# Cross-attention followed by a top-2 mixture of eight experts

A Trainium2 kernel in raw Bass, and a series of changes to it. Each change is traced through the code, then its result is given.

The kernel normalises 1,024 tokens, attends over 256 keys plus one last key per batch, routes each token to two of eight experts and runs the experts over 23 tiles of 128 slots. Sync and Pool move most of the data, PE multiplies into eight PSUM banks, and the scalar and vector engines evacuate the banks and do elementwise work. To form the slot list, the vector queue builds `in_tile` and `at_slot`, Pool builds `row_in_tile`, and PE multiplies them into `bank[5]`, from which `slot_row` follows. Pool gathers each tile's table rows through six buffers and scatters the outputs of the first 21 tiles into `planes`; the last two tiles are added by PE onto banks 4 and 6. Explicit semaphores carry the order between the queues, and `own` makes Pool or the vector queue wait for its own instruction.

## The inputs

The reference program's inputs, by name, type and shape:

~~~text
x: float32 [32, 32, 128]
ctx_1024: float32 [32, 257, 128]
L0_xattn_wq: float32 [128, 128]
L0_xattn_bq: float32 [128]
L0_xattn_wk: float32 [128, 128]
L0_xattn_bk: float32 [128]
L0_xattn_wv: float32 [128, 128]
L0_xattn_bv: float32 [128]
L0_xattn_wo: float32 [128, 128]
L0_xattn_bo: float32 [128]
L0_attn_WA: float32 [128, 128]
L0_attn_WB: float32 [128, 128]
L0_attn_WAf: float32 [128, 128]
L0_attn_WBf: float32 [128, 128]
L0_attn_w1: float32 [1, 128]
L0_attn_w2: float32 [1, 128]
L0_attn_b: float32 [1]
L0_attn_Wc: float32 [1, 128]
L0_ffn_gate_kernel: float32 [128, 8]
L0_ffn_w0: float32 [8, 128, 512]
L0_ffn_w1: float32 [8, 128, 512]
L0_ffn_wo: float32 [8, 512, 128]
~~~

## The kernel

This version passes the check below. Parts that the changes do not touch are left out, as marked.

~~~python
from contextlib import ExitStack
import concourse.bass as bass
from concourse import mybir
F32 = mybir.dt.float32
F32R = mybir.dt.float32r
BF16 = mybir.dt.bfloat16
I32 = mybir.dt.int32
U32 = mybir.dt.uint32
ALU = mybir.AluOpType
ACT = mybir.ActivationFunctionType
AX = mybir.AxisListType
B, SQ, D = 32, 32, 128
SKV = 257
KEYS = 256
H, HD = 16, 8
G, J = 4, 4
TOK = B * SQ
NT = TOK // 128
BPT = 128 // SQ
E, F, FC = 8, 512, 4
HALF = TOK // 2
HT = NT // 2
TOPK = 2
SLOT_TILES = (TOPK * TOK + E * 127) // 128
SLOT_BUFS = 6
Y_BUFS = 4
LATE = 2
STORED = SLOT_TILES - LATE
TABLE_ROWS = TOPK * TOK
ROW = D + 2
EPS = 1e-5
Q_SCALE = float(HD) ** -0.5
W_Q, W_K, W_V, W_O, W_B, W_BF = (slice(n * D, (n + 1) * D) for n in range(6))
V_BQ, V_BK, V_BV, V_W1, V_W2, V_B = (slice(n, n + 1) for n in range(6))
KV_BUFS, CTX_BUFS = 4, 3
HEAD_GROUPS = ((0, 1), (1, 4), (4, 6), (6, 8))
LATE_TILES = (4, 8)
def build(nc, x, ctx_keys, ctx_last, weights, vectors, rows, gate, w01, wo, out):
    with ExitStack() as stack:
        def sb(name, shape, dt=F32):
            return stack.enter_context(nc.sbuf_tensor(name, shape, dt))
        def sem(name):
            return stack.enter_context(nc.semaphore(name))
# ... lines 44 to 101 left out
        square = sb("square", [128, E, E])
        n_tiles = sb("n_tiles", [128, E])
        first_tile = sb("first_tile", [128, E])
        end_tile = sb("end_tile", [128, E])
        slot = sb("slot", [128, NT, E])
        slot_of = sb("slot_of", [128, TOPK, NT])
        slot_at = sb("slot_at", [128, TOPK, NT], U32)
        slot_tile = sb("slot_tile", [128, TOPK, NT], U32)
        slot_in_tile = sb("slot_in_tile", [128, TOPK, NT], U32)
        row_back = sb("row_back", [128, 2, TOPK, NT])
        slot_nos = sb("slot_nos", [128, 128])
        in_tile = sb("in_tile", [128, TOPK, NT, SLOT_TILES])
        row_in_tile = sb("row_in_tile", [128, 2, TOPK * NT, SLOT_TILES], BF16)
        at_slot = sb("at_slot", [128, TOPK * NT, 128], BF16)
        slot_row = sb("slot_row", [128, SLOT_TILES], U32)
        tile_after = sb("tile_after", [1, SLOT_TILES, E])
        tile_expert_f = sb("tile_expert_f", [1, SLOT_TILES])
        tile_expert = sb("tile_expert", [1, SLOT_TILES], I32)
        rows_tok = sb("rows_tok", [128, NT, TOPK, ROW])
        empty_row = sb("empty_row", [128, ROW])
        w01_sb = sb("w01_sb", [128, E, 2, F])
        wo_sb = sb("wo_sb", [128, E, FC, D])
        table_loader = sb("table_loader", [128, 1])
# ... lines 125 to 138 left out
        planes = nc.dram_tensor("planes", (TOPK * TOK, D), F32).ap()
        table = nc.dram_tensor("table", (TABLE_ROWS + 1, ROW), F32).ap()
        bank = [stack.enter_context(nc.psum_tensor(f"bank{n}", [128, 512], F32)) for n in range(8)]
# ... lines 142 to 144 left out
        o_bank = bank[7]
        x_in = [sem(f"x_in{n}") for n in range(2)]
        w_in, vec_in, row_in, gate_in, last_in = (
            sem(n) for n in ("w_in", "vec_in", "row_in", "gate_in", "last_in"))
        ctx_in = [sem(f"ctx_in{n}") for n in range(CTX_BUFS)]
        expert_in, table_stored = sem("expert_in"), sem("table_stored")
        slot_in = [sem(f"slot_in{n}") for n in range(SLOT_BUFS)]
        y_stored = [sem(f"y_stored{n}") for n in range(Y_BUFS)]
        plane_in = [sem(f"plane_in{n}") for n in range(2 * TOPK)]
        planes_added, sum_ready, out_done = sem("planes_added"), sem("sum_ready"), sem("out_done")
        kv_done, kv_ready, kv_bias_ready, k_last_ready, qbd_ready = (
            sem(n) for n in ("kv_done", "kv_ready", "kv_bias_ready", "k_last_ready", "qbd_ready"))
        scores_done, max_ready, probs_ready, pt_done, pt0_ready, pt1_ready = (
            sem(n) for n in ("scores_done", "max_ready", "probs_ready", "pt_done", "pt0_ready", "pt1_ready"))
        last_kept, pv_done, o_masked_ready, o_half_ready, o_added = (
            sem(n) for n in ("last_kept", "pv_done", "o_masked_ready", "o_half_ready", "o_added"))
        masks_ready, scales_ready, scale_rows_ready, spread_done, spread_read, att_ready = (
            sem(n) for n in ("masks_ready", "scales_ready", "scale_rows_ready", "spread_done", "spread_read", "att_ready"))
        slot_turned, slot_ft_ready, gate_half_done, up_half_done, silu_ready, hid_ready = (
# ... lines 164 to 193 left out
        def tile(t):
            return slice(t * 128, (t + 1) * 128)
        def half(n):
            return slice(n * HALF, (n + 1) * HALF)
        def half_tiles(n):
            return slice(n * HT, (n + 1) * HT)
        def half_batches(n):
            return slice(n * B // 2, (n + 1) * B // 2)
        def mixed(n, t):
            return bank[(6, 4)[n] + t // 2][:, (D + 1) * (t % 2):(D + 1) * (t % 2 + 1)]
        def y_stores(s):
            return 16 * (s // Y_BUFS + 1)
        def late_step(b):
            i = LATE_TILES[0] + (b - 1) // 2
            if b < 1 or i >= LATE_TILES[1]:
                return None, None
            return ("turn", "queries")[(b - 1) % 2], i
        def slot_loads(s):
            return 16 * (s // SLOT_BUFS + 1)
        @block.sync
        def _(sp):
            sp.dma_start(x_tok[:, 0, :], x[tile(0), :]).then_inc(x_in[0], 16)
            sp.dma_start(vec_sb[:], vectors).then_inc(vec_in, 16)
            sp.dma_start(x_tok[:, 1:NT, :], x[128:TOK, :].rearrange("(t p) d -> p t d", p=128)).then_inc(x_in[1], 16)
            sp.dma_start(ctx_sb[0][:, 1:BPT, :], ctx_keys[:, 1:BPT, :]).then_inc(ctx_in[0], 16)
            for i in range(1, CTX_BUFS):
                sp.dma_start(ctx_sb[i][:], ctx_keys[:, BPT * i:BPT * (i + 1), :]).then_inc(ctx_in[i], 16)
            sp.dma_start(row_sb[:], rows.partition_broadcast(128)).then_inc(row_in, 16)
            sp.dma_start(gate_sb[:], gate).then_inc(gate_in, 16)
            sp.wait_ge(empty_ready, 1)
            sp.dma_start(table[TABLE_ROWS:TABLE_ROWS + 1, :], empty_row[0:1, :]).then_inc(table_stored, 16)
            sp.wait_ge(zero_ready, 1)
            sp.dma_start(w01_sb[:, 0, :, :], w01[0]).then_inc(expert_in, 16)
            sp.dma_start(wo_sb[:, 0, :, :], wo[0]).then_inc(expert_in, 16)
            for i in range(1, B // BPT):
                if i >= CTX_BUFS:
                    sp.wait_ge(kv_done, BPT * (i - CTX_BUFS + 1))
                    sp.dma_start(ctx_sb[i % CTX_BUFS][:], ctx_keys[:, BPT * i:BPT * (i + 1), :]
                                 ).then_inc(ctx_in[i % CTX_BUFS], 16)
                sp.dma_start(w01_sb[:, i, :, :], w01[i]).then_inc(expert_in, 16)
                sp.dma_start(wo_sb[:, i, :, :], wo[i]).then_inc(expert_in, 16)
            for c in range(TOPK):
                sp.dma_start(planes[TOK * c:TOK * (c + 1), :].rearrange("(p t) d -> p t d", t=NT),
                             zero_rows[:].unsqueeze(1).to_broadcast([128, NT, D])).then_inc(planes_cleared, 16)
            for c in range(TOPK):
                if c == 1:
                    sp.wait_ge(twin_ready, 2)
                sp.wait_ge(top_w_ready, c + 1)
                sp.dma_start(table[TOK * c:TOK * (c + 1), :].rearrange("(t p) r -> p t r", p=128),
                             rows_tok[:, :, c, :]).then_inc(table_stored, 16)
            for s in range(STORED - Y_BUFS, STORED):
                sp.wait_ge(y_stored[s % Y_BUFS], y_stores(s))
            for n in range(2):
                for c in range(TOPK):
                    sp.dma_start(planes_sb[c][:, half_tiles(n), :],
                                 planes[TOK * c:TOK * (c + 1), :].rearrange("(p t) d -> p t d", t=NT)[:, half_tiles(n), :]
                                 ).then_inc(plane_in[TOPK * n + c], 16)
            for n in range(2):
                sp.wait_ge(sum_ready, n + 1)
                sp.dma_start(out[half(n), :].rearrange("(t p) d -> p t d", p=128), out_sb[:, half_tiles(n), :]
                             ).then_inc(out_done, 16)
            sp.wait_ge(out_done, 16 * 2)
        @block.gpsimd
        def _(pool):
            steps = [0]
            def own(ins):
                steps[0] += 1
                ins.then_inc(pool_step, 1)
                pool.wait_ge(pool_step, steps[0])
            def inverse_roots(nth):
                pool.wait_ge(var_ready, 2 * nth - 1)
                first = slice(0, HT)
                own(pool.tensor_tensor(rstd[:, first], var_eps[:, first], minus_half[:, first], ALU.pow))
                pool.tensor_tensor(shift[:], minus_mean[:], rstd[:, first], ALU.mult).then_inc(shift_ready, 1)
                pool.wait_ge(var_ready, 2 * nth)
                second = slice(HT, NT)
                pool.tensor_tensor(rstd[:, second], var_eps[:, second], minus_half[:, second], ALU.pow
                                   ).then_inc(rstd_ready, 1)
            def head_inverse_roots(n):
                pool.wait_ge(head_var, n + 1)
                t = slice(*HEAD_GROUPS[n])
                if n >= 2:
                    own(pool.tensor_tensor(rstd[:, t], var_eps[:, t], minus_half[:, t], ALU.pow))
                else:
                    own(pool.tensor_tensor(rstd[:, t], var_eps[:, t], minus_half[:, t], ALU.pow))
                    pool.tensor_tensor(shift[:, t], minus_mean[:, t], rstd[:, t], ALU.mult).then_inc(head_shift, 1)
            def late_normalise(i):
                pool.tensor_scalar(norm_tok[:, i, :], x_tok[:, i, :], mean_var[:, i, 0:1], rstd[:, i:i + 1],
                                   ALU.subtract, ALU.mult).then_inc(late_normed, 1)
            own(pool.memset(minus_half[:], -0.5))
            own(pool.memset(ident[:], 0.0))
            pool.affine_select(out=ident[:], in_=ident[:], compare_op=ALU.not_equal, fill=1.0, base=0,
                               pattern=[[-1, 128]], channel_multiplier=1).then_inc(consts_ready, 1)
            own(pool.memset(head_block[:], 1.0))
            own(pool.affine_select(out=head_block[:], in_=head_block[:], compare_op=ALU.is_ge, fill=0.0,
                                   base=0, pattern=[[-HD, H]], channel_multiplier=1))
            pool.affine_select(out=head_block[:], in_=head_block[:], compare_op=ALU.is_ge, fill=0.0,
                               base=HD - 1, pattern=[[HD, H]], channel_multiplier=-1).then_inc(blocks_ready, 1)
            head_inverse_roots(0)
            head_inverse_roots(1)
            def expert_constants():
# ... lines 295 to 297 left out
                pool.affine_select(out=head_rows[:], in_=head_rows[:], compare_op=ALU.is_ge, fill=0.0,
                                   base=SQ - 1, pattern=[[SQ, J], [0, HD]], channel_multiplier=-1).then_inc(blocks_ready, 1)
                pool.iota(expert_no[:], [[1, E]], base=0, channel_multiplier=0,
                          allow_small_or_imprecise_dtypes=True).then_inc(consts_ready, 1)
                pool.memset(zero_rows[:], 0.0).then_inc(zero_ready, 1)
                own(pool.memset(empty_row[:], 0.0))
                pool.memset(empty_row[:, D + 1:ROW], float(TOPK * TOK)).then_inc(empty_ready, 1)
                pool.iota(rows_tok[:, :, :, D + 1], [[1, NT], [TOK, TOPK]], base=0, channel_multiplier=NT,
                          allow_small_or_imprecise_dtypes=True).then_inc(consts_ready, 1)
                pool.iota(token_no[:], [[1, NT], [NT, 128]], base=0, channel_multiplier=0,
                          allow_small_or_imprecise_dtypes=True).then_inc(token_no_ready, 1)
                pool.iota(tile_starts[:], [[128, E]], base=0, channel_multiplier=0,
                          allow_small_or_imprecise_dtypes=True).then_inc(consts_ready, 1)
                pool.iota(tile_no[:], [[1, SLOT_TILES]], base=0, channel_multiplier=0,
                          allow_small_or_imprecise_dtypes=True).then_inc(consts_ready, 1)
                pool.iota(row_back[:, 0, :, :], [[-TOK, TOPK], [-128, NT]], base=TABLE_ROWS - 128, channel_multiplier=0,
                          allow_small_or_imprecise_dtypes=True)
                pool.iota(row_back[:, 1, :, :], [[0, TOPK], [0, NT]], base=128, channel_multiplier=-1,
                          allow_small_or_imprecise_dtypes=True).then_inc(consts_ready, 1)
                pool.iota(slot_nos[:], [[1, 128]], base=0, channel_multiplier=0,
                          allow_small_or_imprecise_dtypes=True).then_inc(consts_ready, 1)
                pool.memset(ones[:], 1.0).then_inc(consts_ready, 1)
                own(pool.memset(before[:], 1.0))
                own(pool.memset(expert_before[:], 1.0))
                pool.affine_select(out=before[:], in_=before[:], compare_op=ALU.is_gt, fill=0.0, base=0,
                                   pattern=[[1, 128]], channel_multiplier=-1).then_inc(consts_ready, 1)
                pool.affine_select(out=expert_before[:], in_=expert_before[:], compare_op=ALU.is_gt, fill=0.0,
                                   base=0, pattern=[[1, E], [-1, E]], channel_multiplier=0).then_inc(consts_ready, 1)
            def gate_columns(m):
                pool.wait_ge(vec_in, 16)
                if m < 2:
                    pool.tensor_copy(turn_gate[m][:, 0:D], ident[:])
                    pool.tensor_copy(turn_gate[m][:, D:D + 1], vec_sb[:, (V_W1, V_W2)[m]]).then_inc(turn_gate_ready, 1)
                else:
                    pool.memset(turn_gate[2][:, D:D + 1], 0.0)
                    pool.tensor_scalar(turn_gate[2][:, 0:D], ident[:], -1.0, None, ALU.mult).then_inc(turn_gate_ready, 1)
            def residual(i):
                pool.wait_ge(row_in, 16)
                pool.wait_ge(x_in[min(i, 1)], 16)
                pool.tensor_tensor(x1_tok[:, i, :], x_tok[:, i, :], row_sb[:, 0, :], ALU.add).then_inc(xbo_ready, 1)
            def last_key(b):
                if b >= KV_BUFS:
                    pool.wait_ge(scores_done, G * (b - KV_BUFS + 1))
                pool.tensor_copy(kv_sb[b % KV_BUFS][:, 0, KEYS:SKV], k_last[:, b:b + 1]).then_inc(k_last_ready, 1)
            def queries(i):
                if i >= 2:
                    pool.wait_ge(scores_done, G * BPT * (i - 1))
                if i < LATE_TILES[0]:
                    pool.wait_ge(head_q_ready, 1)
                else:
                    pool.wait_ge(late_q_ready, i - LATE_TILES[0] + 1)
                shape = [128, BPT, J, SQ]
                pool.tensor_tensor(qbd_sb[i % 2][:],
                                   q_ft[:, tile(i)].rearrange("p (k q) -> p k q", q=SQ).unsqueeze(2).to_broadcast(shape),
                                   head_mask[:].unsqueeze(1).unsqueeze(3).to_broadcast(shape), ALU.mult
                                   ).then_inc(qbd_ready, 1)
            def keep_last(b):
                pool.wait_ge(probs_ready, G * (b + 1))
                pool.tensor_copy(sum_last[:, 1, b, :], p_sb[b % 2][:, :, KEYS]).then_inc(last_kept, 1)
            def add_heads(b):
                pool.wait_ge(o_masked_ready, b + 1)
                m, h = o_masked[b % 2], o_half[b % 2]
                pool.tensor_tensor(h[:], m[:, 0:2, :], m[:, 2:4, :], ALU.add).then_inc(o_half_ready, 1)
                pool.wait_ge(o_half_ready, b + 1)
                pool.tensor_tensor(o_ft[:, SQ * b:SQ * (b + 1)], h[:, 0, :], h[:, 1, :], ALU.add).then_inc(o_added, 1)
            def spread_scales(i):
                pool.wait_ge(scales_ready, i + 1)
                if i >= 1:
                    pool.wait_ge(spread_done, i)
                shape = [128, 2 * BPT * G, SQ]
                pool.tensor_tensor(scale_rows[:].rearrange("p s k g q -> p (s k g) q"),
                                   scales[:].rearrange("p s n -> p (s n)").unsqueeze(2).to_broadcast(shape),
                                   query_ident[:].unsqueeze(1).to_broadcast(shape), ALU.mult).then_inc(scale_rows_ready, 1)
            pool.wait_ge(kl_ready, 1)
            last_key(0)
            last_key(1)
            expert_constants()
            pool.wait_ge(masks_ready, 2)
            for b in range(B + 2):
                if b + 2 < B:
                    last_key(b + 2)
                if 1 <= b <= B:
                    keep_last(b - 1)
                if b % BPT == 1 and b + BPT < B:
                    queries(b // BPT + 1)
                if b >= 2:
                    add_heads(b - 2)
                if b % BPT == 1 and b > BPT:
                    spread_scales(b // BPT - 1)
                if b in (0, 3):
                    head_inverse_roots(2 + b // 3)
                if b < 2 * (NT - LATE_TILES[0]) and b % 2 == 0:
                    late_normalise(LATE_TILES[0] + b // 2)
                if b % BPT == 2 and 2 <= b // BPT < 5:
                    gate_columns(b // BPT - 2)
                if b % BPT in (0, 3) and 2 <= b // BPT < 6:
                    residual(2 * (b // BPT - 2) + b % BPT // 3)
# ... lines 395 to 401 left out
            for n in range(2):
                t = half_tiles(n)
                pool.tensor_tensor(u_x1[:, t, :], norm_tok[:, t, :], x1_tok[:, t, :], ALU.add).then_inc(u_x1_ready, 1)
            inverse_roots(2)
            for n in range(2):
                t = half_tiles(n)
                pool.wait_ge(normed[n], 2)
                pool.tensor_copy(rows_tok[:, t, 1, 0:D], rows_tok[:, t, 0, 0:D]).then_inc(twin_ready, 1)
            def gather(s):
                pool.indirect_dma_start(slot_sb[s % SLOT_BUFS][:], None, table,
                                        bass.IndirectOffsetOnAxis(slot_row[:, s:s + 1], 0)
                                        ).then_inc(slot_in[s % SLOT_BUFS], 16)
            pool.wait_ge(in_tile_ready, 1)
            ne = [128, TOPK, NT, SLOT_TILES]
            for part in range(2):
                pool.tensor_tensor(row_in_tile[:, part, :, :].rearrange("p (c t) s -> p c t s", c=TOPK), in_tile[:],
                                   row_back[:, part, :, :].unsqueeze(3).to_broadcast(ne), ALU.mult
                                   ).then_inc(row_in_tile_ready, 1)
            pool.wait_ge(table_stored, 16 * (TOPK + 1))
            pool.wait_ge(slot_row_ready, 1)
            for s in range(SLOT_BUFS):
                gather(s)
            last_row = pool.to_reg(TOPK * TOK - 1)
            pool.wait_ge(planes_cleared, 16 * TOPK)
            for s in range(STORED):
                pool.wait_ge(y_ready, s + 1)
                pool.indirect_dma_start(
                    planes, bass.IndirectOffsetOnAxis(y_row[s % Y_BUFS][:], 0), y_sb[s % Y_BUFS][:], None,
                    bounds_check=last_row, oob_is_err=False).then_inc(y_stored[s % Y_BUFS], 16)
                if s + SLOT_BUFS < SLOT_TILES:
                    pool.wait_ge(slot_turned, s + 1)
                    pool.wait_ge(meta_kept, s + 1)
                    gather(s + SLOT_BUFS)
            for n in range(2):
                t = half_tiles(n)
                for c in range(TOPK):
                    pool.wait_ge(plane_in[TOPK * n + c], 16)
                pool.tensor_tensor(planes_sb[1][:, t, :], planes_sb[0][:, t, :], planes_sb[1][:, t, :], ALU.add
                                   ).then_inc(planes_added, 1)
        @block.scalar
        def _(act):
            def normalise(nth, src, dst):
                act.wait_ge(shift_ready, nth)
                for t in range(HT):
                    last = act.activation(dst[:, t, :], src[:, t, :], ACT.Identity, scale=rstd[:, t:t + 1],
                                          bias=shift[:, t:t + 1])
                last.then_inc(normed[0], 1)
            def features(nth, src_bank):
                act.wait_ge(norm_turned, 2 * nth - 1)
                act.activation(norm_ft[:, half(0)], src_bank[:], ACT.Copy).then_inc(norm_ft_ready[0], 1)
# ... lines 452 to 456 left out
            def head_normalise(n):
                act.wait_ge(head_shift, n + 1)
                for t in range(*HEAD_GROUPS[n]):
                    last = act.activation(norm_tok[:, t, :], x_tok[:, t, :], ACT.Identity, scale=rstd[:, t:t + 1],
                                          bias=shift[:, t:t + 1])
                last.then_inc(head_normed[n], 1)
            def head_features(n, src):
                act.wait_ge(head_turned, n + 1)
                t = slice(128 * HEAD_GROUPS[n][0], 128 * HEAD_GROUPS[n][1])
                act.activation(norm_ft[:, t], src, ACT.Copy).then_inc(head_ft_ready, 1)
# ... lines 467 to 472 left out
            def softmax(b):
                if b >= 2:
                    act.wait_ge(pt_done, 2 * (b - 1))
                    act.wait_ge(last_kept, b - 1)
                for g in range(G):
                    act.wait_ge(max_ready, G * b + g + 1)
                    act.activation(p_sb[b % 2][:, g, :], s_bank[g][:, 0:SKV], ACT.Exp, bias=neg_max[b % 2][:, g:g + 1],
                                   accum_out=sum_last[:, 0, b, g:g + 1]).then_inc(probs_ready, 1)
            def turned(b):
                for t in range(2):
                    act.wait_ge(pt_done, 2 * b + t + 1)
                    if b >= 2:
                        act.wait_ge(pv_done, b - 1)
                    act.activation(pt_sb[b % 2][:, t, :], pt_bank[t][:], ACT.Copy).then_inc((pt0_ready, pt1_ready)[t], 1)
# ... lines 487 to 514 left out
            def slot_features(s):
                act.wait_ge(slot_turned, s + 1)
                if s >= 2:
                    act.wait_ge(up_half_done, s - 1)
                act.activation(slot_ft[s % 2][:], bank[7][:, 0:128], ACT.Copy).then_inc(slot_ft_ready, 1)
            def gate_weights(s):
                expert = act.value_load(tile_expert[0:1, s:s + 1], min_val=0, max_val=E - 1)
                if s >= 2:
                    act.wait_ge(gate_half_done, s - 1)
                act.activation(w01_now[s % 2][:, 0, :], w01_sb[:, bass.ds(expert, 1), 0, :].rearrange("p e f -> p (e f)"),
                               ACT.Copy).then_inc(gate_w_ready, 1)
# ... lines 526 to 529 left out
            for s in range(SLOT_TILES):
                if s + 1 < SLOT_TILES:
                    slot_features(s + 1)
                act.wait_ge(gate_half_done, s + 1)
                if s >= 2:
                    act.wait_ge(hid_ready, s - 1)
                act.activation(silu_sb[s % 2][:], bank[s % 2][:], ACT.Silu).then_inc(silu_ready, 1)
                if s + 1 < SLOT_TILES:
                    gate_weights(s + 1)
        @block.tensor
        def _(pe):
            def keep_clock_up(products, free_bank):
                for _ in range(products):
                    pe.matmul(free_bank[:], ident[:], w_sb[:, 0:512], start=True, stop=True)
            def turn(nth, n, src, dst):
                pe.wait_ge(normed[n], nth)
                for t in range(HT):
                    last = pe.transpose(dst[:, tile(t)], src[:, HT * n + t, :], ident[:])
                last.then_inc(norm_turned, 1)
            def keep_warm(products):
                for _ in range(products):
                    pe.matmul(bank[3][:, 0:128], ident[:], ident[:], start=True, stop=True)
            def head_turn(n, dst):
                pe.wait_ge(head_normed[n], 1)
                first = HEAD_GROUPS[n][0]
                for t in range(*HEAD_GROUPS[n]):
                    last = pe.transpose(dst[:, tile(t - first)], norm_tok[:, t, :], ident[:])
                last.then_inc(head_turned, 1)
            def head_queries(n, dst):
                pe.wait_ge(head_ft_ready, n + 1)
                t = slice(128 * HEAD_GROUPS[n][0], 128 * HEAD_GROUPS[n][1])
                pe.matmul(dst, w_sb[:, W_Q], norm_ft[:, t], start=True, stop=True).then_inc(head_q_done, 1)
            def keys_values(b):
                if b >= 1:
# ... lines 564 to 575 left out
            def scores(b):
# ... lines 577 to 582 left out
                for g in range(G):
# ... lines 584 to 586 left out
                    pe.matmul(s_bank[g][:, 0:SKV], qbd_sb[b // BPT % 2][rows, b % BPT, :, :].rearrange("p j q -> p (j q)"),
                              kv_sb[b % KV_BUFS][rows, 0, :], start=True, stop=True).then_inc(scores_done, 1)
            def turn_probs(b):
                pe.wait_ge(probs_ready, G * (b + 1))
                for t in range(2):
                    if b >= 1:
                        pe.wait_ge((pt0_ready, pt1_ready)[t], b)
                    for g in range(G):
                        last = pe.transpose(pt_bank[t][:, tile(g)], p_sb[b % 2][:, g, tile(t)], ident[:])
                    last.then_inc(pt_done, 1)
            def spread(i):
                pe.wait_ge(scale_rows_ready, i + 1)
                for g in range(G):
                    last = pe.matmul(o_bank[SQ * g:SQ * (g + 1), 128:128 + 2 * 128], head_rows[:].rearrange("p j d -> p (j d)"),
                                     scale_rows[:, :, :, g, :], start=True, stop=True)
                last.then_inc(spread_done, 1)
# ... lines 603 to 651 left out
            def output_product(n):
                pe.wait_ge(att_ready, HT * (n + 1))
                for t in range(HT):
                    last = pe.matmul(bank[2 + n][:, tile(t)], att_ft[:, tile(HT * n + t)], w_sb[:, W_O],
                                     start=True, stop=True)
                last.then_inc(wo_done, 1)
# ... lines 658 to 664 left out
            for n in range(2):
                pe.wait_ge(norm_ft_ready[n], 1)
                for m in range(2):
                    pe.matmul(bank[2 * m + n][:], w_sb[:, (W_B, W_BF)[m]], norm_ft[:, half(n)],
                              start=True, stop=True).then_inc(mix_done, 1)
            pe.wait_ge(turn_gate_ready, 3)
            for n in range(2):
# ... lines 672 to 695 left out
                                 stop=(t == NT - 1))
            last.then_inc(ranks_done, 1)
            pe.matmul(bank[6][:, 0:NT * E], before[:], chosen[:].rearrange("p t e -> p (t e)"),
                      start=True, stop=False, skip_group_check=True)
            for t in range(1, NT):
                last = pe.matmul(bank[6][:, t * E:NT * E], ones[:],
                                 chosen[:, 0:NT - t, :].rearrange("p t e -> p (t e)"),
                                 start=False, stop=(t == NT - 1), skip_group_check=True)
            last.then_inc(ranks_done, 1)
            pe.wait_ge(row_in_tile_ready, 2)
            for n in range(TOPK * NT):
                if n % NT == 0:
                    pe.wait_ge(at_slot_ready, n // NT + 1)
                for part in range(2):
                    last = pe.matmul(bank[5][:, 0:SLOT_TILES], at_slot[:, n, :], row_in_tile[:, part, n, :],
                                     start=(n == 0 and part == 0), stop=(n == TOPK * NT - 1 and part == 1))
            last.then_inc(slot_row_done, 1)
            for n in range(2):
                pe.matmul(bank[(4, 6)[n]][:], ident[:], x2_tok[:, half_tiles(n), :].rearrange("p t d -> p (t d)"),
                          start=True, stop=False, skip_group_check=True)
            def turn_slots(s):
                pe.wait_ge(slot_in[s % SLOT_BUFS], slot_loads(s))
                if s >= 1:
                    pe.wait_ge(slot_ft_ready, s)
                pe.transpose(bank[7][:, 0:128], slot_sb[s % SLOT_BUFS][:, 0:D], ident[:]).then_inc(slot_turned, 1)
            def half_hidden(s, m):
                if m == 0:
# ... lines 723 to 730 left out
            def project(s):
                pe.wait_ge(hid_ready, s + 1)
                if s >= 1:
                    pe.wait_ge(y_ready, s)
                for c in range(FC):
                    last = pe.matmul(bank[5][:, 0:D], hid_ft[s % 2][:, c, :],
                                     wo_sb[:, bass.ds(expert[s], 1), c, :].rearrange("p e d -> p (e d)"),
                                     start=(c == 0), stop=(c == FC - 1))
                last.then_inc(y_done, 1)
            def spread_late(s):
                pe.wait_ge(late_at_ready, s - STORED + 1)
                pe.wait_ge(y_ready, s + 1)
                for n in range(2):
                    for t in range(HT):
                        last = pe.matmul(bank[(4, 6)[n]][:, tile(t)], late_at[s - STORED][:, HT * n + t, :],
                                         y_sb[s % Y_BUFS][:], start=False, stop=(s == SLOT_TILES - 1), skip_group_check=True)
                    last.then_inc(late_spread, 1)
            pe.wait_ge(tile_expert_ready, 1)
            pe.wait_ge(expert_in, 32 * E)
            expert = {}
            def load_expert(s):
                expert[s] = pe.value_load(tile_expert[0:1, s:s + 1], min_val=0, max_val=E - 1)
            load_expert(0)
            turn_slots(0)
            for s in range(SLOT_TILES):
# ... lines 756 to 758 left out
                if s + 1 < SLOT_TILES:
                    turn_slots(s + 1)
                half_hidden(s, 1)
                if s >= 1:
                    project(s - 1)
                if s > STORED:
                    spread_late(s - 1)
            project(SLOT_TILES - 1)
            spread_late(SLOT_TILES - 1)
        @block.vector
        def _(dve):
            steps = [0]
            def own(ins):
                steps[0] += 1
                ins.then_inc(dve_step, 1)
                dve.wait_ge(dve_step, steps[0])
            def statistics(n, src):
                for t in range(HT * n, HT * (n + 1)):
                    last = dve.bn_stats(stats[:, t, :], src[:, t, :])
# ... lines 778 to 785 left out
            def normalise(nth, src, dst):
                dve.wait_ge(rstd_ready, nth)
                for t in range(HT, NT):
                    last = dve.tensor_scalar(dst[:, t, :], src[:, t, :], mean_var[:, t, 0:1],
                                             rstd[:, t:t + 1], ALU.subtract, ALU.mult)
                last.then_inc(normed[1], 1)
            def features(nth, src_bank):
                dve.wait_ge(norm_turned, 2 * nth)
                dve.tensor_copy(norm_ft[:, half(1)], src_bank[:]).then_inc(norm_ft_ready[1], 1)
            def head_statistics(n):
# ... lines 796 to 804 left out
                if n < 2:
                    dve.tensor_scalar(minus_mean[:, t], mean_var[:, t, 0], -1.0, None, ALU.mult)
                dve.tensor_scalar(var_eps[:, t], mean_var[:, t, 1], EPS, None, ALU.add).then_inc(head_var, 1)
            def first_queries(batches):
                dve.wait_ge(vec_in, 16)
# ... lines 810 to 812 left out
                for k in batches:
                    dve.scalar_tensor_tensor(
                        out=qbd_sb[0][:, k, :, :], in0=pt_bank[1][:, SQ * k:SQ * (k + 1)].unsqueeze(1).to_broadcast(shape),
                        scalar=vec_sb[:, V_BQ], in1=scaled_mask[:].unsqueeze(2).to_broadcast(shape),
                        op0=ALU.add, op1=ALU.mult).then_inc(first_q_ready, 1)
            def head_query_rows():
                dve.wait_ge(head_q_done, 2)
                dve.tensor_scalar(q_ft[:, 128:512], o_bank[:, 0:384], vec_sb[:, V_BQ], Q_SCALE, ALU.add, ALU.mult
                                  ).then_inc(head_q_ready, 1)
# ... lines 822 to 844 left out
            def keys_values(b):
                dve.wait_ge(kv_done, b + 1)
                if b >= KV_BUFS:
                    dve.wait_ge(pv_done, b - KV_BUFS + 1)
                dve.tensor_tensor(kv_sb[b % KV_BUFS][:, :, 0:KEYS], kv_bank[:].rearrange("p (s k) -> p s k", s=2), kv_bias[:],
                                  ALU.add).then_inc(kv_ready, 1)
# ... lines 851 to 873 left out
            def scale_last(i):
                dve.wait_ge(spread_done, i + 1)
                dve.wait_ge(kl_ready, 1)
                shape = [128, BPT, SQ]
                dve.tensor_tensor(last_part[:].rearrange("p (k q) -> p k q", q=SQ),
                                  o_bank[:, 256:384].rearrange("p (k q) -> p k q", q=SQ),
                                  v_last[:, BPT * i:BPT * (i + 1)].unsqueeze(2).to_broadcast(shape), ALU.mult)
            def scale_keys(i):
                dve.wait_ge(o_added, BPT * (i + 1))
                dve.tensor_tensor(keys_part[:], o_bank[:, 128:256], o_ft[:, tile(i)], ALU.mult).then_inc(spread_read, 1)
            def finish_tile(i):
                dve.wait_ge(spread_read, i + 1)
                dve.scalar_tensor_tensor(out=att_ft[:, tile(i)], in0=last_part[:], scalar=vec_sb[:, V_BV],
                                         in1=keys_part[:], op0=ALU.add, op1=ALU.add).then_inc(att_ready, 1)
# ... lines 888 to 949 left out
            own(last)
            dve.tensor_tensor(chosen[:], pick[:, 0, :, :], pick[:, 1, :, :], ALU.add).then_inc(chosen_ready, 1)
            ee = [128, E, E]
            dve.wait_ge(ranks_done, 1)
# ... lines 954 to 964 left out
            own(last)
            own(dve.tensor_reduce(slot_of[:], pick[:], AX.X, ALU.add))
            own(dve.tensor_copy(slot_at[:], slot_of[:]))
            dve.tensor_scalar(slot_tile[:], slot_at[:], 7, None, ALU.logical_shift_right)
            own(dve.tensor_scalar(slot_in_tile[:], slot_at[:], 127, None, ALU.bitwise_and))
            ne = [128, TOPK, NT, SLOT_TILES]
            dve.tensor_tensor(in_tile[:], slot_tile[:].unsqueeze(3).to_broadcast(ne),
                              tile_no[:].unsqueeze(1).unsqueeze(1).to_broadcast(ne), ALU.is_equal).then_inc(in_tile_ready, 1)
            for c in range(TOPK):
                shape = [128, NT, 128]
                dve.tensor_tensor(at_slot[:, NT * c:NT * (c + 1), :], slot_in_tile[:, c, :].unsqueeze(2).to_broadcast(shape),
                                  slot_nos[:].unsqueeze(1).to_broadcast(shape), ALU.is_equal).then_inc(at_slot_ready, 1)
            dve.wait_ge(slot_row_done, 1)
            dve.tensor_scalar(slot_row[:], bank[5][:, 0:SLOT_TILES], -1.0, float(TABLE_ROWS), ALU.mult, ALU.add
                              ).then_inc(slot_row_ready, 1)
            se = [1, SLOT_TILES, E]
            own(dve.tensor_tensor(end_tile[:], first_tile[:], n_tiles[:], ALU.add))
            own(dve.tensor_tensor(tile_after[:], tile_no[0:1, 0:SLOT_TILES].unsqueeze(2).to_broadcast(se),
                                  end_tile[0:1, :].unsqueeze(1).to_broadcast(se), ALU.is_ge))
            own(dve.tensor_reduce(tile_expert_f[:], tile_after[:], AX.X, ALU.add))
            dve.tensor_scalar(tile_expert[:], tile_expert_f[:], float(E - 1), None, ALU.min
                              ).then_inc(tile_expert_ready, 1)
            def keep_meta(s):
                dve.wait_ge(slot_in[s % SLOT_BUFS], slot_loads(s))
                dve.tensor_copy(slot_meta[:, s, :], slot_sb[s % SLOT_BUFS][:, D:ROW]).then_inc(meta_kept, 1)
            def up_weights(s):
                expert = dve.value_load(tile_expert[0:1, s:s + 1], min_val=0, max_val=E - 1)
                if s >= 2:
                    dve.wait_ge(up_half_done, s - 1)
                dve.tensor_copy(w01_now[s % 2][:, 1, :], w01_sb[:, bass.ds(expert, 1), 1, :].rearrange("p e f -> p (e f)")
                                ).then_inc(up_w_ready, 1)
            def place_late(s):
                n = s - STORED
                dve.wait_ge(meta_kept, s + 1)
                own(dve.tensor_scalar(late_token[n][:], slot_meta[:, s, 1:2], float(TOK), -float(TOK), ALU.is_ge, ALU.mult))
                own(dve.tensor_tensor(late_token[n][:], late_token[n][:], slot_meta[:, s, 1:2], ALU.add))
                dve.wait_ge(token_no_ready, 1)
                dve.tensor_scalar(late_at[n][:], token_no[:], late_token[n][:], None, ALU.is_equal).then_inc(late_at_ready, 1)
            def weigh_output(s):
                dve.wait_ge(y_done, s + 1)
                dve.wait_ge(meta_kept, s + 1)
                if s >= Y_BUFS:
                    dve.wait_ge(y_stored[s % Y_BUFS], y_stores(s - Y_BUFS))
                if s < STORED:
                    dve.tensor_copy(y_row[s % Y_BUFS][:], slot_meta[:, s, 1:2])
                dve.tensor_scalar(y_sb[s % Y_BUFS][:], bank[5][:, 0:D], slot_meta[:, s, 0:1], None,
                                  ALU.mult).then_inc(y_ready, 1)
            dve.wait_ge(expert_in, 32 * E)
            dve.wait_ge(tile_expert_ready, 1)
            up_weights(0)
            keep_meta(0)
            for s in range(SLOT_TILES):
# ... lines 1017 to 1022 left out
                    dve.wait_ge(y_done, s - 1)
                dve.tensor_tensor(hid_ft[s % 2][:].rearrange("p c r -> p (c r)"), silu_sb[s % 2][:], bank[2 + s % 2][:],
                                  ALU.mult).then_inc(hid_ready, 1)
                if s >= 1:
                    weigh_output(s - 1)
                if STORED <= s + 1 < SLOT_TILES:
                    place_late(s + 1)
            weigh_output(SLOT_TILES - 1)
            for n in range(2):
                dve.wait_ge(late_spread, 2 * (LATE - 1) + n + 1)
                dve.wait_ge(planes_added, n + 1)
                dve.tensor_tensor(out_sb[:, half_tiles(n), :].rearrange("p t d -> p (t d)"), bank[(4, 6)[n]][:],
                                  planes_sb[1][:, half_tiles(n), :].rearrange("p t d -> p (t d)"), ALU.add
                                  ).then_inc(sum_ready, 1)
def kernel(**inputs):
    import numpy as np
    import concourse.bacc as bacc
    from concourse.bass_utils import run_bass_kernel_spmd
    a = {name: np.asarray(value) for name, value in inputs.items()}
    ctx = a["ctx_1024"].transpose(2, 0, 1)
# ... lines 1043 to 1057 left out
    args = [nc.dram_tensor(name, v.shape, mybir.dt.from_np(v.dtype), kind="ExternalInput").ap()
            for name, v in arrays.items()]
    out = nc.dram_tensor("out", (TOK, D), F32, kind="ExternalOutput").ap()
# ... lines 1061 to 1064 left out
~~~

## The check

Each version is built for the chip and then run in the instruction-level simulator with its race detector on. The run must end, and the outputs must be finite and agree with the reference within bounds. A version can fail by a data race (a PSUM bank conflict among them), a semaphore race, a deadlock, NaN or inf, wrong values, a read of memory that it has not written, or a refusal by the build. The simulator fills memory that was never written with NaN and refuses most reads of bytes that still belong to an earlier tile.

## Change 1, to the kernel above

~~~diff
--- before.py
+++ after.py
@@ -971,9 +971,10 @@
             dve.tensor_tensor(in_tile[:], slot_tile[:].unsqueeze(3).to_broadcast(ne),
                               tile_no[:].unsqueeze(1).unsqueeze(1).to_broadcast(ne), ALU.is_equal).then_inc(in_tile_ready, 1)
             for c in range(TOPK):
-                shape = [128, NT, 128]
-                dve.tensor_tensor(at_slot[:, NT * c:NT * (c + 1), :], slot_in_tile[:, c, :].unsqueeze(2).to_broadcast(shape),
-                                  slot_nos[:].unsqueeze(1).to_broadcast(shape), ALU.is_equal).then_inc(at_slot_ready, 1)
+                for t in range(NT):
+                    last = dve.tensor_scalar(at_slot[:, NT * c + t, :], slot_nos[:], slot_in_tile[:, c, t:t + 1], None,
+                                             ALU.is_equal)
+                last.then_inc(at_slot_ready, 1)
             dve.wait_ge(slot_row_done, 1)
             dve.tensor_scalar(slot_row[:], bank[5][:, 0:SLOT_TILES], -1.0, float(TABLE_ROWS), ALU.mult, ALU.add
                               ).then_inc(slot_row_ready, 1)
~~~

The change builds `at_slot` with one `tensor_scalar` per token tile, taking a column of `slot_in_tile` as the per-partition scalar, in place of one broadcast `tensor_tensor` per choice. Two things are to be checked: whether a U32 scalar from `slot_in_tile` compares by value with the F32 `slot_nos`, and whether `at_slot_ready`, raised only by the last of eight instructions, covers all eight writes.

`slot_in_tile` is U32 and is written as `slot_at` under `ALU.bitwise_and` with 127, so it holds 0 to 127. `slot_nos` is F32 and holds 0 to 127 from its iota. The Trainium skill, on its page "DVE: scalar operands, raw-bit mode, write accounting and state across instructions", states that a per-partition scalar is read at its own dtype and converted to fp32, 32-bit unsigned included. Both sides of `ALU.is_equal` are therefore exact small integers, and the 1 or 0 is exact in BF16. The scalar is not stale: its writer is wrapped in `own`, which waits on `dve_step` before the loop.

For each `c` the eight instructions write rows `NT * c + t`, which are disjoint: rows 0 to 7, then 8 to 15. The vector engine's queue is strict FIFO, and an increment attached to an instruction fires on its completion, so the eighth completes behind the other seven, an order that the vector queue's `normalise` already relies on. PE waits for `n // NT + 1`: count 1 covers rows 0 to 7 and count 2 covers rows 8 to 15.

Verdict: it passes the check.

Result: the version passed the check.

## Change 2, to the kernel above

This one passes the check and is taken as given; a later change starts from it.

~~~diff
--- before.py
+++ after.py
@@ -4,6 +4,7 @@
 F32 = mybir.dt.float32
 F32R = mybir.dt.float32r
 BF16 = mybir.dt.bfloat16
+F16 = mybir.dt.float16
 I32 = mybir.dt.int32
 U32 = mybir.dt.uint32
 ALU = mybir.AluOpType
@@ -108,11 +109,11 @@
         slot_at = sb("slot_at", [128, TOPK, NT], U32)
         slot_tile = sb("slot_tile", [128, TOPK, NT], U32)
         slot_in_tile = sb("slot_in_tile", [128, TOPK, NT], U32)
-        row_back = sb("row_back", [128, 2, TOPK, NT])
-        slot_nos = sb("slot_nos", [128, 128])
+        row_back = sb("row_back", [128, TOPK, NT])
+        slot_nos = sb("slot_nos", [128, 128], F16)
         in_tile = sb("in_tile", [128, TOPK, NT, SLOT_TILES])
-        row_in_tile = sb("row_in_tile", [128, 2, TOPK * NT, SLOT_TILES], BF16)
-        at_slot = sb("at_slot", [128, TOPK * NT, 128], BF16)
+        row_in_tile = sb("row_in_tile", [128, TOPK * NT, SLOT_TILES], F16)
+        at_slot = sb("at_slot", [128, TOPK * NT, 128], F16)
         slot_row = sb("slot_row", [128, SLOT_TILES], U32)
         tile_after = sb("tile_after", [1, SLOT_TILES, E])
         tile_expert_f = sb("tile_expert_f", [1, SLOT_TILES])
@@ -310,9 +311,7 @@
                           allow_small_or_imprecise_dtypes=True).then_inc(consts_ready, 1)
                 pool.iota(tile_no[:], [[1, SLOT_TILES]], base=0, channel_multiplier=0,
                           allow_small_or_imprecise_dtypes=True).then_inc(consts_ready, 1)
-                pool.iota(row_back[:, 0, :, :], [[-TOK, TOPK], [-128, NT]], base=TABLE_ROWS - 128, channel_multiplier=0,
-                          allow_small_or_imprecise_dtypes=True)
-                pool.iota(row_back[:, 1, :, :], [[0, TOPK], [0, NT]], base=128, channel_multiplier=-1,
+                pool.iota(row_back[:], [[-TOK, TOPK], [-128, NT]], base=TABLE_ROWS, channel_multiplier=-1,
                           allow_small_or_imprecise_dtypes=True).then_inc(consts_ready, 1)
                 pool.iota(slot_nos[:], [[1, 128]], base=0, channel_multiplier=0,
                           allow_small_or_imprecise_dtypes=True).then_inc(consts_ready, 1)
@@ -380,9 +379,11 @@
                     keep_last(b - 1)
                 if b % BPT == 1 and b + BPT < B:
                     queries(b // BPT + 1)
+                if b == B:
+                    spread_scales(NT - 1)
                 if b >= 2:
                     add_heads(b - 2)
-                if b % BPT == 1 and b > BPT:
+                if b % BPT == 1 and BPT < b < B:
                     spread_scales(b // BPT - 1)
                 if b in (0, 3):
                     head_inverse_roots(2 + b // 3)
@@ -413,10 +414,8 @@
                                         ).then_inc(slot_in[s % SLOT_BUFS], 16)
             pool.wait_ge(in_tile_ready, 1)
             ne = [128, TOPK, NT, SLOT_TILES]
-            for part in range(2):
-                pool.tensor_tensor(row_in_tile[:, part, :, :].rearrange("p (c t) s -> p c t s", c=TOPK), in_tile[:],
-                                   row_back[:, part, :, :].unsqueeze(3).to_broadcast(ne), ALU.mult
-                                   ).then_inc(row_in_tile_ready, 1)
+            pool.tensor_tensor(row_in_tile[:].rearrange("p (c t) s -> p c t s", c=TOPK), in_tile[:],
+                               row_back[:].unsqueeze(3).to_broadcast(ne), ALU.mult).then_inc(row_in_tile_ready, 1)
             pool.wait_ge(table_stored, 16 * (TOPK + 1))
             pool.wait_ge(slot_row_ready, 1)
             for s in range(SLOT_BUFS):
@@ -702,13 +701,12 @@
                                  chosen[:, 0:NT - t, :].rearrange("p t e -> p (t e)"),
                                  start=False, stop=(t == NT - 1), skip_group_check=True)
             last.then_inc(ranks_done, 1)
-            pe.wait_ge(row_in_tile_ready, 2)
+            pe.wait_ge(row_in_tile_ready, 1)
             for n in range(TOPK * NT):
                 if n % NT == 0:
                     pe.wait_ge(at_slot_ready, n // NT + 1)
-                for part in range(2):
-                    last = pe.matmul(bank[5][:, 0:SLOT_TILES], at_slot[:, n, :], row_in_tile[:, part, n, :],
-                                     start=(n == 0 and part == 0), stop=(n == TOPK * NT - 1 and part == 1))
+                last = pe.matmul(bank[5][:, 0:SLOT_TILES], at_slot[:, n, :], row_in_tile[:, n, :],
+                                 start=(n == 0), stop=(n == TOPK * NT - 1))
             last.then_inc(slot_row_done, 1)
             for n in range(2):
                 pe.matmul(bank[(4, 6)[n]][:], ident[:], x2_tok[:, half_tiles(n), :].rearrange("p t d -> p (t d)"),
~~~

## Change 3, on top of change 2

~~~diff
--- before.py
+++ after.py
@@ -152,7 +152,8 @@
         slot_in = [sem(f"slot_in{n}") for n in range(SLOT_BUFS)]
         y_stored = [sem(f"y_stored{n}") for n in range(Y_BUFS)]
         plane_in = [sem(f"plane_in{n}") for n in range(2 * TOPK)]
-        planes_added, sum_ready, out_done = sem("planes_added"), sem("sum_ready"), sem("out_done")
+        planes_added, planes_on_bank, sum_ready, out_done = (
+            sem(n) for n in ("planes_added", "planes_on_bank", "sum_ready", "out_done"))
         kv_done, kv_ready, kv_bias_ready, k_last_ready, qbd_ready = (
             sem(n) for n in ("kv_done", "kv_ready", "kv_bias_ready", "k_last_ready", "qbd_ready"))
         scores_done, max_ready, probs_ready, pt_done, pt0_ready, pt1_ready = (
@@ -204,6 +205,8 @@
             return bank[(6, 4)[n] + t // 2][:, (D + 1) * (t % 2):(D + 1) * (t % 2 + 1)]
         def y_stores(s):
             return 16 * (s // Y_BUFS + 1)
+        def plane_half(n, c):
+            return planes[TOK * c:TOK * (c + 1), :].rearrange("(p t) d -> p t d", t=NT)[:, half_tiles(n), :]
         def late_step(b):
             i = LATE_TILES[0] + (b - 1) // 2
             if b < 1 or i >= LATE_TILES[1]:
@@ -244,11 +247,8 @@
                              rows_tok[:, :, c, :]).then_inc(table_stored, 16)
             for s in range(STORED - Y_BUFS, STORED):
                 sp.wait_ge(y_stored[s % Y_BUFS], y_stores(s))
-            for n in range(2):
-                for c in range(TOPK):
-                    sp.dma_start(planes_sb[c][:, half_tiles(n), :],
-                                 planes[TOK * c:TOK * (c + 1), :].rearrange("(p t) d -> p t d", t=NT)[:, half_tiles(n), :]
-                                 ).then_inc(plane_in[TOPK * n + c], 16)
+            for n, c in ((1, 0), (0, 1)):
+                sp.dma_start(planes_sb[c][:, half_tiles(n), :], plane_half(n, c)).then_inc(plane_in[TOPK * n + c], 16)
             for n in range(2):
                 sp.wait_ge(sum_ready, n + 1)
                 sp.dma_start(out[half(n), :].rearrange("(t p) d -> p t d", p=128), out_sb[:, half_tiles(n), :]
@@ -431,12 +431,11 @@
                     pool.wait_ge(slot_turned, s + 1)
                     pool.wait_ge(meta_kept, s + 1)
                     gather(s + SLOT_BUFS)
-            for n in range(2):
-                t = half_tiles(n)
-                for c in range(TOPK):
-                    pool.wait_ge(plane_in[TOPK * n + c], 16)
-                pool.tensor_tensor(planes_sb[1][:, t, :], planes_sb[0][:, t, :], planes_sb[1][:, t, :], ALU.add
-                                   ).then_inc(planes_added, 1)
+            for c in range(TOPK):
+                pool.wait_ge(plane_in[c], 16)
+            t = half_tiles(0)
+            pool.tensor_tensor(planes_sb[1][:, t, :], planes_sb[0][:, t, :], planes_sb[1][:, t, :], ALU.add
+                               ).then_inc(planes_added, 1)
         @block.scalar
         def _(act):
             def normalise(nth, src, dst):
@@ -535,6 +534,10 @@
                 act.activation(silu_sb[s % 2][:], bank[s % 2][:], ACT.Silu).then_inc(silu_ready, 1)
                 if s + 1 < SLOT_TILES:
                     gate_weights(s + 1)
+            for s in range(STORED - Y_BUFS, STORED):
+                act.wait_ge(y_stored[s % Y_BUFS], y_stores(s))
+            for n, c in ((0, 0), (1, 1)):
+                act.dma_start(planes_sb[c][:, half_tiles(n), :], plane_half(n, c)).then_inc(plane_in[TOPK * n + c], 16)
         @block.tensor
         def _(pe):
             def keep_clock_up(products, free_bank):
@@ -741,7 +744,8 @@
                 for n in range(2):
                     for t in range(HT):
                         last = pe.matmul(bank[(4, 6)[n]][:, tile(t)], late_at[s - STORED][:, HT * n + t, :],
-                                         y_sb[s % Y_BUFS][:], start=False, stop=(s == SLOT_TILES - 1), skip_group_check=True)
+                                         y_sb[s % Y_BUFS][:], start=False, stop=(n == 0 and s == SLOT_TILES - 1),
+                                         skip_group_check=True)
                     last.then_inc(late_spread, 1)
             pe.wait_ge(tile_expert_ready, 1)
             pe.wait_ge(expert_in, 32 * E)
@@ -763,6 +767,9 @@
                     spread_late(s - 1)
             project(SLOT_TILES - 1)
             spread_late(SLOT_TILES - 1)
+            pe.wait_ge(plane_in[TOPK], 16)
+            pe.matmul(bank[6][:], ident[:], planes_sb[0][:, half_tiles(1), :].rearrange("p t d -> p (t d)"),
+                      start=False, stop=True, skip_group_check=True).then_inc(planes_on_bank, 1)
         @block.vector
         def _(dve):
             steps = [0]
@@ -969,9 +976,10 @@
             dve.tensor_tensor(in_tile[:], slot_tile[:].unsqueeze(3).to_broadcast(ne),
                               tile_no[:].unsqueeze(1).unsqueeze(1).to_broadcast(ne), ALU.is_equal).then_inc(in_tile_ready, 1)
             for c in range(TOPK):
-                shape = [128, NT, 128]
-                dve.tensor_tensor(at_slot[:, NT * c:NT * (c + 1), :], slot_in_tile[:, c, :].unsqueeze(2).to_broadcast(shape),
-                                  slot_nos[:].unsqueeze(1).to_broadcast(shape), ALU.is_equal).then_inc(at_slot_ready, 1)
+                for t in range(NT):
+                    last = dve.tensor_scalar(at_slot[:, NT * c + t, :], slot_nos[:], slot_in_tile[:, c, t:t + 1], None,
+                                             ALU.is_equal)
+                last.then_inc(at_slot_ready, 1)
             dve.wait_ge(slot_row_done, 1)
             dve.tensor_scalar(slot_row[:], bank[5][:, 0:SLOT_TILES], -1.0, float(TABLE_ROWS), ALU.mult, ALU.add
                               ).then_inc(slot_row_ready, 1)
@@ -1027,8 +1035,12 @@
                     place_late(s + 1)
             weigh_output(SLOT_TILES - 1)
             for n in range(2):
-                dve.wait_ge(late_spread, 2 * (LATE - 1) + n + 1)
-                dve.wait_ge(planes_added, n + 1)
+                if n == 0:
+                    dve.wait_ge(late_spread, 2 * LATE - 1)
+                    dve.wait_ge(planes_added, 1)
+                else:
+                    dve.wait_ge(planes_on_bank, 1)
+                    dve.wait_ge(plane_in[TOPK + 1], 16)
                 dve.tensor_tensor(out_sb[:, half_tiles(n), :].rearrange("p t d -> p (t d)"), bank[(4, 6)[n]][:],
                                   planes_sb[1][:, half_tiles(n), :].rearrange("p t d -> p (t d)"), ALU.add
                                   ).then_inc(sum_ready, 1)
~~~

The change splits the plane loads between the sync and scalar queues, adds plane 0's second half by a matmul onto `bank[6]`, and builds `at_slot` with per-tile `tensor_scalar` instructions. Two things are to be checked: whether that matmul accumulates onto the complete sum in `bank[6]` before the vector read, and whether the scalar queue's `y_stored` waits cover every scatter into `planes` before its loads.

`bank[6]` is seeded by the `x2_tok` matmul with `start=True` over all 512 columns. `spread_late(21)` and `spread_late(22)` add with `start=False`, and the new matmul, also `start=False`, follows both. The Trainium skill, on its page "PSUM — Partial Sum Buffer", states that such a matmul adds where the written bit is set and that PSUM writes land in issue order. `planes_on_bank` at 1 thus covers the whole sum. PE first waits for `plane_in[2]`, raised only by sync's (1, 0) load. The vector read waits for `planes_on_bank` and for `plane_in[3]`, raised only by the scalar queue's (1, 1) load.

The scatters are s = 0 to 20. Semaphore 0 receives six, totalling 96, and the other three receive five each, totalling 80. The scalar queue waits for s = 17 to 20, which asks for 80, 80, 80 and 96: every total in full, before its `dma_start` is issued.

The `at_slot` loop writes rows 0 to 15 once on a strict FIFO queue, and each eighth instruction raises `at_slot_ready`.

Verdict: it passes the check.

Result: the version passed the check.

## Change 4, on top of change 3

~~~diff
--- before.py
+++ after.py
@@ -247,8 +247,11 @@
                              rows_tok[:, :, c, :]).then_inc(table_stored, 16)
             for s in range(STORED - Y_BUFS, STORED):
                 sp.wait_ge(y_stored[s % Y_BUFS], y_stores(s))
-            for n, c in ((1, 0), (0, 1)):
-                sp.dma_start(planes_sb[c][:, half_tiles(n), :], plane_half(n, c)).then_inc(plane_in[TOPK * n + c], 16)
+            for n in range(2):
+                for c in range(TOPK):
+                    sp.dma_start(planes_sb[c][:, half_tiles(n), :],
+                                 planes[TOK * c:TOK * (c + 1), :].rearrange("(p t) d -> p t d", t=NT)[:, half_tiles(n), :]
+                                 ).then_inc(plane_in[TOPK * n + c], 16)
             for n in range(2):
                 sp.wait_ge(sum_ready, n + 1)
                 sp.dma_start(out[half(n), :].rearrange("(t p) d -> p t d", p=128), out_sb[:, half_tiles(n), :]
@@ -431,11 +434,12 @@
                     pool.wait_ge(slot_turned, s + 1)
                     pool.wait_ge(meta_kept, s + 1)
                     gather(s + SLOT_BUFS)
-            for c in range(TOPK):
-                pool.wait_ge(plane_in[c], 16)
-            t = half_tiles(0)
-            pool.tensor_tensor(planes_sb[1][:, t, :], planes_sb[0][:, t, :], planes_sb[1][:, t, :], ALU.add
-                               ).then_inc(planes_added, 1)
+            for n in range(2):
+                t = half_tiles(n)
+                for c in range(TOPK):
+                    pool.wait_ge(plane_in[TOPK * n + c], 16)
+                pool.tensor_tensor(planes_sb[1][:, t, :], planes_sb[0][:, t, :], planes_sb[1][:, t, :], ALU.add
+                                   ).then_inc(planes_added, 1)
         @block.scalar
         def _(act):
             def normalise(nth, src, dst):
~~~

The change makes the sync queue load all four plane halves and Pool add both halves, leaving the scalar queue's loads, the `bank[6]` matmul and the final vector waits as they are. Two things are to be checked: whether 16 on each `plane_in` semaphore means no write to that half of `planes_sb` is pending, and whether plane 0's second half enters `out_sb` exactly once.

Sync now loads (n, c) = (0, 0), (0, 1), (1, 0) and (1, 1) on `plane_in[0]` to `plane_in[3]`. The scalar queue still loads (0, 0) and (1, 1). Just before these loads both queues wait on the same `y_stored` counts, and neither waits for the other's load. Two transfers therefore write `planes_sb[0][:, half_tiles(0), :]`, and `plane_in[0]` runs to 32. The Trainium skill, on its page "DMA: Bandwidth & Descriptors", states that only a completion semaphore orders two DMAs, and that two in flight on one semaphore can fill a count before the first has fully landed. Pool's wait for 16 can pass on eight engines from each, with other partitions still stale. The two unordered writes are a data race at each queue's first plane load.

Plane 0's second half enters `bank[6]` by the matmul, and Pool's `n == 1` pass also adds it into `planes_sb[1]`. The vector read adds both, and waits for no second `planes_added`. This second fault comes later: the matmul and Pool's add both stand behind `plane_in` counts that these loads raise.

Verdict: it fails with a data race.

Result: the version failed with a data race.

~~~text
RaceCondition: Single-core race (core 0)
WRITE(pt_sb0) without proper synchronization with prior op WRITE(pt_sb0) that updates plane_in0 to 16, but this WRITE only waited on plane_in0 >= 0. Both are SDMA packets (numbered per (queue, engine) ring, over the whole run, in the order their producers registered them): prior is packets on HWDGE queue of SP (qSPDynamicHW) engines 0,1,2,3,4,5,6,7,8,9,10,11,12,13,14,15 (#34 on engine 0); current is packets on HWDGE queue of Activation (qActDynamicHW) engines 0,1,2,3,4,5,6,7,8,9,10,11,12,13,14,15 (#3 on engine 0): different DMA queues, and nothing but a waited semaphore orders packets across q [cut]
[cut]
~~~
